# A change to a kernel

A Trainium2 kernel in raw Bass. Each change is traced through the code before it is run; then its result is given, and at the end why.

## The kernel

This version passes the check below. Parts that the changes do not touch are left out, as marked.

~~~python
import concourse.bass as bass
from concourse import mybir
from contextlib import ExitStack
from itertools import count
def gnn_layers_kernel(nc, x, src, dst, edge_attr, W, bias, coeffs, paths, out):
    fp32, bf16, fp16 = mybir.dt.float32, mybir.dt.bfloat16, mybir.dt.float16
    i32, u32 = mybir.dt.int32, mybir.dt.uint32
    ALU, ACT, AX = mybir.AluOpType, mybir.ActivationFunctionType, mybir.AxisListType
    ds = bass.ds
    P = 128
    N, D = x.shape
    E = edge_attr.shape[0]
    NP = coeffs.shape[0]
    U = 32
    EPS = 1e-5
    C = -(-N // P)
    assert C % 2 == 0
    LAST = N - (C - 1) * P
    K = D // P
    T = 7
    S4 = 4
# ... lines 22 to 38 stand in the diff
    LATE = 14
# ... lines 40 to 45 stand in the diff
    DEG_A = 6
    CW = C * P
    AW = CW + M
# ... lines 49 to 54 stand in the diff
    BANK = 512
    FIELDS = [1, 3, 2]
    WORDS = [NP, -(-NP // 3), PG // 2]
# ... lines 58 to 69 stand in the diff
        for n in sizes:
            at.append(at[-1] + n)
        return at
    def tiles_before(cut):
        return offsets([b - a for a, b in cut])
    ctx = ExitStack()
    with ctx:
        def sb(name, shape, dt):
            return ctx.enter_context(nc.sbuf_tensor(name, shape, dt))
        def sem(name):
# ... lines 80 to 90 stand in the diff
            def __init__(self, mem):
                self.mem, self.at = mem, 0
            def take(self, words):
                self.at += words
                return self.mem[:, self.at - words:self.at]
        in_x2, in_x1, in_q = Carve(x2_mem), Carve(x1_mem), Carve(q_mem)
        w_rows = in_x2.take(K * D).rearrange("p (k n) -> p k n", k=K)
        wT = in_x2.take(K * D).rearrange("p (k n) -> p k n", k=K)
        h1 = in_x2.take(D)
        h1T = in_x2.take(D)
        key_hot = in_x2.take(RING * KW // 2).bitcast(bf16).rearrange("p (r n) -> p r n", r=RING)
        iota_h = in_x2.take(KW // 2).bitcast(fp16)
# ... lines 103 to 118 stand in the diff
        shift = in_x1.take(C)
        deg = in_x1.take(C)
        dis = in_x1.take(C)
        deg_max = in_x1.take(1)
        deg_max_all = in_x1.take(1)
        deg_max_i = in_x1.take(1).bitcast(i32)
        stats2 = in_x1.take(6)
# ... lines 126 to 136 stand in the diff
        minus_row = spare.take(COLS)
        src_row = spare.take(COLS)
        tmp_c = spare.take(COLS)
        keys = spare.take(TI)
        in_window = spare.take(TI)
        clamped = spare.take(TI)
        keys_next = spare.take(TI)
        span = spare.take(2 * SIDES)
        span_all = spare.take(2 * SIDES)
# ... lines 146 to 151 left out
        after_counts.at = max(after_counts.at, spare.at)
# ... lines 153 to 163 left out
        before = laid[:, 3, :]
        first = laid[:, 4, :]
# ... lines 166 to 171 left out
        dst_rel = sb("dst_rel", [P, COLS], fp32)[:, :]
        src_cols = sb("src_cols", [P, COLS], i32)[:, :]
        src_now = sb("src_now", [P, TI], i32)
        iota_f = sb("iota_f", [P, M], fp32)
        shift_w = sb("shift_w", [P, WINDOWS], fp32)
        base_f = sb("base_f", [P, SIDES], fp32)
        meta = sb("meta", [P, SIDES + ITEMS + 1], i32)
        n_kept = meta[0:1, SIDES + ITEMS:SIDES + ITEMS + 1]
        coef = sb("coef", [P, NP], fp32)
        packed = sb("packed", [1, sum(WORDS)], i32)
        zeros_b = sb("zeros_b", [1, BANK], bf16)
# ... lines 183 to 194 stand in the diff
        key_sums = [psum[:, s * BANK:s * BANK + KW] for s in range(2)]
        MIX = 4
        x_in, idx_in, w_in, small_in = sem("x_in"), sem("idx_in"), sem("w_in"), sem("small_in")
        pads_set, iota_done, ident_done = sem("pads_set"), sem("iota_done"), sem("ident_done")
        consts_ready, zeros_set, countsT_init = sem("consts_ready"), sem("zeros_set"), sem("countsT_init")
        span_ready, span_reduced, meta_ready = sem("span_ready"), sem("span_reduced"), sem("meta_ready")
        v_chain, a_chain0, a_chain1, g_chain = sem("v_chain"), sem("a_chain0"), sem("a_chain1"), sem("g_chain")
        var_ready, root_ready = sem("var_ready"), sem("root_ready")
        norm_ready, h1_ready, h1_transposed = sem("norm_ready"), sem("h1_ready"), sem("h1_transposed")
        h1T_ready, w_transposed, wT_ready = sem("h1T_ready"), sem("w_transposed"), sem("wT_ready")
        hw_summed, hw_saved, rows_ready = sem("hw_summed"), sem("hw_saved"), sem("rows_ready")
        hots_ready, hots_used = sem("hots_ready"), sem("hots_used")
        counts_b_ready, deg_max_ready, deg_max_known = sem("counts_b_ready"), sem("deg_max_ready"), sem("deg_max_known")
        parts_in = [sem(f"part{i}_ready") for i in range(PARTS)]
        rest_ready = sem("rest_ready")
        degrees_ready, countsT_cleared = sem("degrees_ready"), sem("countsT_cleared")
        counts_added, keys_ready, key_step = sem("counts_added"), sem("keys_ready"), sem("key_step")
        g_ready, agg_summed, y_ready = sem("g_ready"), sem("agg_summed"), sem("y_ready")
        xs_ready, h2_ready = sem("xs_ready"), sem("h2_ready")
        h2_stored = [sem(f"h2_stored{i}") for i in range(2)]
# ... lines 215 to 221 stand in the diff
        idx_copied, out_added = sem("idx_copied"), sem("out_added")
        paths_in, place_rows_ready, places_ready = sem("paths_in"), sem("place_rows_ready"), sem("places_ready")
        paths_ready, path_step = sem("paths_ready"), sem("path_step")
        pool_steps, vector_steps = sem("pool_steps"), sem("vector_steps")
        def agg_bank(c):
            return c if c < AHEAD else 4 + c % 4
        def group(turn, s):
            return turn * TURN + TURN + s + 1
        def group_before(turn, s):
            return turn * TURN + s + 1
        def item_turns(eng, item, turns, body, bases=False):
            at = None
            if bases:
                at = [eng.value_load(meta[0:1, ds(item * S4 + s, 1)], min_val=0, max_val=N) for s in range(S4)]
            far = eng.value_load(meta[0:1, ds(item + SIDES, 1)], min_val=0, max_val=N - 1)
            with eng.Fori(0, (far >> 5) + 1) as window:
                turn = eng.snap(turns, min_val=0, max_val=ITEMS * WINDOWS - 1)
                body(window, turn, at)
                eng.reg_add(turns, turns, 1)
        def keep_rows(eng, rows, at, window):
            for s in range(S4):
                eng.reg_mov(rows[s], at[s] + window * M)
                eng.reg_alu(rows[s], rows[s], N, ALU.min)
# ... lines 245 to 251 left out
        def unpack(eng, word, field, fields, base):
            r = eng.alloc_register(f"offset{next(unpacked)}")
            if field:
                eng.reg_alu(r, word, base ** field, ALU.python_divide)
                word = r
            if field < fields - 1:
                eng.reg_alu(r, word, base, ALU.python_mod)
            return eng.snap(r, donate=True, min_val=0, max_val=base - U)
# ... lines 260 to 268 stand in the diff
            sp.dma_start(path_vals[0:NP, 4:5], coeffs.rearrange("(n a) -> n a", a=1)).then_inc(paths_in, 16)
            sp.dma_start(path_cols_i[0:NP, :], paths).then_inc(paths_in, 16)
            sp.dma_start(path_rows_i, paths.rearrange("(a n) c -> a (n c)", a=1).broadcast_to([P, NP * 3])).then_inc(paths_in, 16)
            sp.wait_ge(meta_ready, 1)
            turn_count = counter(sp, "sp_turn")
            def load(item, turn):
                for j in range(2):
                    at = tiles_before(CUT[j])
                    sp.wait_ge(multiplied, group_before(turn, j * G + G - 1))
# ... lines 278 to 302 stand in the diff
            pool.wait_ge(pads_set, 1)
            nc.gpsimd.memset(dst_i, NOWHERE).then_inc(pads_set, 1)
# ... lines 305 to 311 stand in the diff
            nc.gpsimd.affine_select(out=ident, in_=ident, compare_op=ALU.not_equal, fill=1.0, base=0,
                                    pattern=[[-1, P]], channel_multiplier=1).then_inc(ident_done, 1)
            nc.gpsimd.memset(first_row, 0.0).then_inc(g_chain, 1)
            pool.wait_ge(g_chain, 2)
            nc.gpsimd.memset(first_row[0:1, :], 1.0).then_inc(zeros_set, 1)
            pool.wait_ge(zeros_set, 1)
            nc.gpsimd.memset(zeros_b[:, :], 0.0)
            nc.gpsimd.memset(acc[:, :], 0.0).then_inc(zeros_set, 1)
            nc.gpsimd.memset(countsT[:, 0:C // 2, :], 0.0).then_inc(countsT_cleared, 1)
            pool.wait_ge(span_ready, 1)
            nc.gpsimd.partition_all_reduce(span_all, span, P, bass.bass_isa.ReduceOp.max).then_inc(span_reduced, 1)
            pool.wait_ge(zeros_set, 2)
            pool.dma_start(out[N:N + 2 * M, :], acc[0:2 * M, :]).then_inc(out_added, 16)
            pool.wait_ge(meta_ready, 1)
            pool.wait_ge(consts_ready, 4)
            turn_count = counter(pool, "pool_turn0")
            def key_turn(item, window, turn, sizes):
                at = offsets(sizes)
                n = at[-1]
                cols = ds(item * TI, n)
                pool.sem_clear(key_step)
                nc.gpsimd.tensor_tensor(in_window[:, 0:n], dst_rel[:, cols], shift_w[:, ds(window, 1)].broadcast_to([P, n]),
                                        ALU.subtract).then_inc(key_step, 1)
                pool.wait_ge(key_step, 1)
                nc.gpsimd.tensor_scalar(clamped[:, 0:n], in_window[:, 0:n], 0.0, float(M - 1), ALU.max, ALU.min).then_inc(key_step, 1)
                nc.gpsimd.tensor_tensor(keys_next[:, 0:n], in_window[:, 0:n], src_chunk[:, cols], ALU.add).then_inc(key_step, 1)
# ... lines 338 to 442 left out
            pool.sem_inc(paths_ready, 1)
            for i in range(2):
                pool.wait_ge(h2_stored[i], 16 * (C // 2))
            pool.wait_ge(xs_stored, 16 * C)
            pool.wait_ge(out_added, 16)
            pool.wait_ge(agg_summed, C)
            pool.sem_inc(acc_ready, 1)
            turn_count = counter(pool, "pool_turn")
            newer = [counter(pool, f"pool_newer{s}", N) for s in range(S4)]
            older = [counter(pool, f"pool_older{s}", N) for s in range(S4)]
            def add_rows(s, rows, turn):
                row = pool.snap(rows[s], min_val=0, max_val=N)
                pool.wait_ge(out_added, turn * (16 * S4) + (16 * s + 16))
                if s == 0:
# ... lines 457 to 504 stand in the diff
            def link(ins):
# ... lines 506 to 526 stand in the diff
            link(nc.vector.tensor_scalar(src_chunk, tmp_c.bitcast(i32), float(M), None, ALU.mult))
# ... lines 528 to 544 stand in the diff
            nc.vector.tensor_copy(meta[:, 0:SIDES], base_f[:, :])
            nc.vector.tensor_copy(meta[:, SIDES:SIDES + ITEMS], tmp_c[:, SIDES:SIDES + ITEMS]).then_inc(meta_ready, 1)
            dve.wait_ge(x_in, 32)
            for c in range(C):
                last = nc.vector.bn_stats(stats[:, c, :], xs[:, c, :])
            link(last)
            for c in range(C):
                last = nc.vector.bn_aggr(mv[:, c, :], stats[:, c, :])
# ... lines 553 to 557 left out
            nc.vector.tensor_scalar(shift, shift, -1.0, None, ALU.mult).then_inc(norm_ready, 1)
            dve.wait_ge(consts_ready, 4)
            dve.wait_ge(countsT_init, C)
            dve.sem_inc(hots_ready, TI)
            turn_count = counter(dve, "dve_turn0")
            rows = [counter(dve, f"dve_row{s}") for s in range(S4)]
            def add_counts(s, half, used):
# ... lines 565 to 567 left out
                to = countsT[:, :, ds(row, M)]
                nc.vector.tensor_tensor(to, key_sums[s % 2].rearrange("p (c n) -> p c n", n=M), to,
                                        ALU.add).then_inc(counts_added, 1)
            def key_hot_turn(item, window, turn, at, sizes):
                first = offsets(sizes)
# ... lines 573 to 618 left out
            for c in range(C):
# ... lines 620 to 635 left out
                nc.vector.tensor_scalar(rs2[:, c % 2, 1:2], mv2[:, 0:1], rs2[:, c % 2, 0:1], -1.0, ALU.mult,
                                        ALU.mult).then_inc(xs_ready, 1)
            turn_count = counter(dve, "dve_turn1")
# ... lines 639 to 646 left out
            def product(s, first, tiles, p):
                word = turning[p // CHUNK % 2][p % CHUNK] if p < STEADY else standing[p - STEADY]
                a = unpack(dve, word, 0, 2, D)
                b = unpack(dve, word, 1, 2, D)
                return nc.vector.tensor_tensor(q[s % 2][:, 0:tiles, p % PG, :], x1[:, first:first + tiles, ds(a, U)],
                                               x2[:, first:first + tiles, ds(b, U)], ALU.mult)
            def late_products(s, first, tiles, p):
                if p < NP:
                    with dve.If(kept_n > p):
# ... lines 656 to 692 stand in the diff
                nc.scalar.activation(countsT[:, c, :], acc[:, 0:1].broadcast_to([P, AW]), ACT.Copy).then_inc(countsT_cleared, 1)
            act.wait_ge(ident_done, 1)
            act.wait_ge(countsT_cleared, 1 + C - C // 2)
            for c in range(C):
                nc.scalar.activation(countsT[:, c, c * P:(c + 1) * P], ident, ACT.Copy).then_inc(countsT_init, 1)
            for k in range(K):
                act.wait_ge(w_transposed, k + 1)
                nc.scalar.activation(wT[:, k, :], ps[4 + k % 2], ACT.Copy).then_inc(wT_ready, 1)
# ... lines 701 to 706 left out
            turn_count = counter(act, "act_turn0")
            def save_features(c):
                act.wait_ge(hw_summed, c + 1)
                to = hw[:, c, :] if isinstance(c, int) else hw[:, ds(c, 1), :].rearrange("p c d -> p (c d)")
                nc.scalar.activation(to, ps[7], ACT.Copy).then_inc(hw_saved, 1)
            def normalise(c):
                act.wait_ge(h1_transposed, c + 1)
                nc.scalar.activation(h1, xs[:, ds(c, 1), :].rearrange("p c d -> p (c d)"), ACT.Relu,
                                     bias=shift[:, ds(c, 1)], scale=rstd[:, ds(c, 1)]).then_inc(h1_ready, 1)
# ... lines 716 to 719 left out
            def row_hot_turn(item, window, turn, sizes):
                first = offsets(sizes)
# ... lines 722 to 755 left out
            for c in range(C):
                rows = P if c < C - 1 else LAST
                act.wait_ge(agg_summed, c + 1)
                nc.scalar.activation(y[:, c % 2, :], ps[agg_bank(c)], ACT.Relu, scale=dis[:, c:c + 1]).then_inc(y_ready, 1)
# ... lines 760 to 762 left out
                if c >= 2:
                    act.wait_ge(h2_stored[c % 2], 16 * (c // 2))
                nc.scalar.activation(h2[:, c % 2, :], xs[:, c, :], ACT.Relu, bias=rs2[:, c % 2, 1:2],
                                     scale=rs2[:, c % 2, 0:1]).then_inc(h2_ready, 1)
                act.dma_start(out[c * P:c * P + rows, :], xs[0:rows, c, :]).then_inc(xs_stored, 16)
                act.wait_ge(h2_ready, c + 1)
                act.dma_start(h2_dram[c * P:c * P + rows, :], h2[0:rows, c % 2, :]).then_inc(h2_stored[c % 2], 16)
            act.wait_ge(paths_ready, 1)
            slots = [act.alloc_register(f"slots_{n}") for n in range(WORDS[2])]
            act.load(slots, packed[0:1, WORDS[0] + WORDS[1]:sum(WORDS)])
            act.sem_inc(a_chain1, 4)
            turn_count = counter(act, "act_turn1")
            def distances(item, window, turn, n):
                act.wait_ge(a_chain1, turn * 4 + 4)
                nc.scalar.activation(rel[:, 0, 0:n], dst_rel[:, ds(item * TI, n)], ACT.Identity, scale=-1.0).then_inc(a_chain1, 1)
                act.wait_ge(a_chain1, turn * 4 + 5)
# ... lines 779 to 799 stand in the diff
                            n = p - (NP - PG)
                            sums = psum[:, ds(unpack(act, slots[n // 2], n % 2, 2, NP * U), U)]
                        last = nc.scalar.activation(S[:, p * U:(p + 1) * U], sums, ACT.Copy, scale=coef[:, p:p + 1])
                    last.then_inc(saved, 1)
            def save_mixed(turn):
# ... lines 805 to 829 stand in the diff
            pe.wait_ge(zeros_set, 2)
            pe.sem_inc(counts_added, 1)
            pe.sem_inc(h1_transposed, 1)
            pe.sem_inc(h1T_ready, 1)
            nc.tensor.matmul(ps[7], acc[:, 0:P], acc[:, :], start=True, stop=True).then_inc(hw_summed, 1)
            nc.tensor.matmul(key_sums[1], acc[:, 0:P], acc[:, 0:KW], start=True, stop=True).then_inc(hots_used, TI)
            pe.wait_ge(ident_done, 1)
            pe.wait_ge(w_in, 16)
            for k in range(K):
                if k >= 2:
                    pe.wait_ge(wT_ready, k - 1)
                for o in range(K):
                    last = nc.tensor.transpose(ps[4 + k % 2][:, o * P:(o + 1) * P], w_rows[:, o, k * P:(k + 1) * P], ident)
                last.then_inc(w_transposed, 1)
# ... lines 844 to 846 left out
            turn_count = counter(pe, "pe_turn0")
            def transpose_features(c):
                pe.wait_ge(h1_ready, c + 1)
                pe.wait_ge(h1T_ready, c + 1)
                for k in range(K):
                    last = nc.tensor.transpose(ps[6][:, k * P:(k + 1) * P], h1[:, k * P:(k + 1) * P], ident)
                last.then_inc(h1_transposed, 1)
            def multiply_features(c):
# ... lines 855 to 857 left out
                for k in range(K):
                    last = nc.tensor.matmul(ps[7], h1T[:, k * P:(k + 1) * P], wT[:, k, :], start=False, stop=(k == K - 1))
# ... lines 860 to 884 left out
            def aggregate(counts, features):
# ... lines 886 to 899 left out
                for c in range(AHEAD, C):
                    if c >= AHEAD + 4:
                        pe.wait_ge(y_ready, c - 3)
                    for m in range(C):
                        last = add(c, m)
                    last.then_inc(agg_summed, 1)
# ... lines 906 to 910 left out
            turn_count = counter(pe, "pe_turn1")
            for g in range(G):
                last = nc.tensor.matmul(ps[g], zeros_b[:, 0:P], zeros_b[:, :], start=True, stop=True)
            last.then_inc(summed, TURN)
            nc.tensor.matmul(ps[MIX], zeros_b[:, 0:P], zeros_b[:, :], start=True, stop=True).then_inc(mixed, 1)
# ... lines 916 to 918 left out
            pe.wait_ge(x1_in[0], 16 * TB)
            for n in range(12):
                nc.tensor.matmul(ps[5][0:M, 0:COLS], iota_f[:, :], dst_rel, start=True, stop=True)
            def mix(g):
                if g == 0:
                    nc.tensor.matmul(ps[MIX], zeros_b[:, 0:P], zeros_b[:, :], start=True, stop=True)
                for p in range(g * PG, (g + 1) * PG):
                    at = unpack(pe, segs[p // 3], p % 3, 3, D)
                    last = nc.tensor.matmul(ps[MIX][:, ds(at, U)], ident, S[:, p * U:(p + 1) * U], start=False, stop=True,
# ... lines 928 to 935 stand in the diff
                for t in range(max(b - a for a, b in cut)):
# ... lines 937 to 965 stand in the diff
                pe.wait_ge(saved, total * G + (g + 1))
                mix(g)
_INS = ["x", "src", "dst", "edge_attr_512", "L0_gnn_W", "L0_gnn_b", "L1_gnn_path_coeffs", "L1_gnn_path_indices"]
def kernel(**inputs):
    import numpy as _np
    import concourse.bacc as _bacc
# ... lines 972 to 975 left out
    for name in _INS:
        a = _np.ascontiguousarray(inputs[name])
        arrays[f"in_{name}"] = a
        args.append(nc.dram_tensor(f"in_{name}", a.shape, _mybir.dt.from_np(a.dtype), kind="ExternalInput").ap())
    n, d = arrays["in_x"].shape
    args.append(nc.dram_tensor("out_0", (n + 64, d), _mybir.dt.float32, kind="ExternalOutput").ap())
# ... lines 982 to 984 left out
~~~

## The check

Each version is built for the chip and then run in the instruction-level simulator with its race detector on. The run must end, and the outputs must be finite and agree with the reference within bounds. A version can fail by a data race, a semaphore race, a deadlock, NaN or inf, wrong values, a read of memory that it has not written, or a refusal by the build. The simulator fills memory that was never written with NaN and refuses most reads of bytes that still belong to an earlier tile.

## Change 1, to the kernel above

~~~diff
--- before.py
+++ after.py
@@ -22,17 +22,20 @@
     M = P // S4
     TI = S4 * T
     TB = TI // 2
-    ITEMS = -(-E // (P * TI))
-    FULL = E // (P * T)
-    TAIL = E - FULL * P * T
+    FULL = E // (P * TI)
+    ITEMS = FULL + 1
     SIDES = S4 * ITEMS
-    assert FULL == SIDES - 2 and 0 < TAIL <= P
-    COLS = FULL * T + 2
-    AT_LAST = (ITEMS - 1) * TI
-    TL = 2 * T + 1
-    NORMAL, LAST_ITEM = [T, T, T, T], [T, T, 1, 1]
+    SF = S4 * FULL
+    TL = 4
+    REST = E - FULL * P * TI
+    TR, TAIL = divmod(REST - (S4 - 1) * P * TL, P)
+    AT_LAST = FULL * TI
+    AT_REST = AT_LAST + (S4 - 1) * TL
+    COLS = AT_REST + TR + 1
+    NORMAL, LAST_ITEM = [T] * S4, [TL] * (S4 - 1) + [TR + 1]
+    assert TL // 2 <= TR < TL and TAIL > 0
     CUT = [[(0, 4), (0, 4), (0, 3), (0, 3)], [(4, 7), (4, 7), (3, 7), (3, 7)]]
-    CUT_LAST = [(0, T), (0, T), (0, 1)]
+    CUT_LAST = [[(0, TL // 2)] * S4, [(TL // 2, n) for n in LAST_ITEM]]
     WINDOWS = N // M + 2
     G = 4
     PG = NP // G
@@ -40,6 +43,7 @@
     SURE = NP - LATE
     assert SURE > (G - 1) * PG
     TURN = 2 * G
+    ORDER, ORDER_END = [0, 1, 3, 2], [0, 1, 2, 3]
     RING = 2 * T
     ROWS_A = 5
     LATER = 4
@@ -49,6 +53,7 @@
     KW = C * M
     AWAY = 4096
     EXACT = 256
+    EARLY = 3
     PARTS = 3
     AHEAD = 4
     NOWHERE = 8192
@@ -58,12 +63,19 @@
     CHUNK = 6
     STEADY = (G - 1) * PG
     assert STEADY % (2 * CHUNK) == 0
-    src_full = src[0:FULL * P * T].rearrange("(b p t) -> p b t", p=P, t=T)
-    dst_full = dst[0:FULL * P * T].rearrange("(b p t) -> p b t", p=P, t=T)
-    src_tail = src[FULL * P * T:E].rearrange("(p t) -> p t", t=1)
-    dst_tail = dst[FULL * P * T:E].rearrange("(p t) -> p t", t=1)
-    edge_full = edge_attr[0:FULL * P * T, :].rearrange("(b p t) d -> p b (t d)", p=P, t=T)
-    edge_tail = edge_attr[FULL * P * T:E, :]
+    def by_partition(edges):
+        a, b, c = FULL * P * TI, FULL * P * TI + (S4 - 1) * P * TL, E - TAIL
+        return [edges[0:a].rearrange("(b p t) -> p b t", p=P, t=T), edges[a:b].rearrange("(b p t) -> p b t", p=P, t=TL),
+                edges[b:c].rearrange("(p t) -> p t", t=TR), edges[c:E].rearrange("(p t) -> p t", t=1)]
+    def by_column(mem):
+        return [mem[:, 0:AT_LAST].rearrange("p (b t) -> p b t", t=T), mem[:, AT_LAST:AT_REST].rearrange("p (b t) -> p b t", t=TL),
+                mem[:, AT_REST:AT_REST + TR], mem[0:TAIL, AT_REST + TR:COLS]]
+    LAST_EDGE = FULL * P * TI
+    edge_full = edge_attr[0:LAST_EDGE, :].rearrange("(b p t) d -> p b (t d)", p=P, t=T)
+    edge_last = [edge_attr[LAST_EDGE + s * P * TL:LAST_EDGE + (s + 1) * P * TL, :].rearrange("(p t) d -> p (t d)", t=TL)
+                 for s in range(S4 - 1)]
+    edge_last.append(edge_attr[E - TAIL - P * TR:E - TAIL, :].rearrange("(p t) d -> p (t d)", t=TR))
+    edge_tail = edge_attr[E - TAIL:E, :]
     h2_dram = nc.dram_tensor("h2_rows", (N, D), fp32).ap()
     def offsets(sizes):
         at = [0]
@@ -80,11 +92,11 @@
             return ctx.enter_context(nc.semaphore(name))
         x1_mem = sb("x1_mem", [P, TI * D], fp32)
         x2_mem = sb("x2_mem", [P, TI * D], fp32)
-        q_mem = sb("q_mem", [P, 2 * TL * PG * U], fp32)
+        q_mem = sb("q_mem", [P, 2 * TB * PG * U], fp32)
         hot_mem = sb("hot_mem", [P, TI * M], fp32)
         x1 = x1_mem[:, :].rearrange("p (t d) -> p t d", d=D)
         x2 = x2_mem[:, :].rearrange("p (t d) -> p t d", d=D)
-        q = [q_mem[:, s * TL * PG * U:(s + 1) * TL * PG * U].rearrange("p (t n u) -> p t n u", n=PG, u=U)
+        q = [q_mem[:, s * TB * PG * U:(s + 1) * TB * PG * U].rearrange("p (t n u) -> p t n u", n=PG, u=U)
              for s in range(2)]
         hot = hot_mem[:, :].rearrange("p (t n) -> p t n", n=M)
         class Carve:
@@ -103,16 +115,17 @@
         row_hot = [hot_mem[:, s * T * P // 2:(s + 1) * T * P // 2].bitcast(bf16).rearrange("p (t n) -> p t n", n=P)
                    for s in range(2)]
         in_agg, in_hot = Carve(x2_mem), Carve(hot_mem)
-        in_agg.take(2 * 4 * D)
+        in_agg.take(sum(b - a for a, b in CUT[0][0:EARLY]) * D)
         counts_b = in_agg.take(C * CW // 2).bitcast(bf16).rearrange("p (c n) -> p c n", c=C)
         hw = in_x1.take((C + 1) * D).rearrange("p (c n) -> p c n", c=C + 1)
         xs = in_x1.take(C * D).rearrange("p (c n) -> p c n", c=C)
         y = in_x1.take(2 * D).rearrange("p (s n) -> p s n", s=2)
         h2 = in_x1.take(2 * D).rearrange("p (s n) -> p s n", s=2)
         rests = [y[:, 0, :], y[:, 1, :], h2[:, 0, :], h2[:, 1, :]]
-        src_i = in_x1.take(COLS).bitcast(i32)
-        src_f = in_x1.take(COLS)
-        dst_f = in_x1.take(COLS)
+        in_idx = Carve(in_x1.take(3 * COLS))
+        src_i = in_idx.take(COLS).bitcast(i32)
+        src_f = in_idx.take(COLS)
+        dst_f = in_idx.take(COLS)
         stats = in_x1.take(C * 6).rearrange("p (c n) -> p c n", c=C)
         mv = in_x1.take(C * 2).rearrange("p (c n) -> p c n", c=C)
         rstd = in_x1.take(C)
@@ -126,11 +139,9 @@
         mv2 = in_x1.take(2)
         rs2 = in_x1.take(2 * 2).rearrange("p (s n) -> p s n", s=2)
         countsT = in_q.take(C * AW).rearrange("p (c n) -> p c n", c=C)
-        iota_mem = in_q.take(CW)
-        iota_i = iota_mem.bitcast(i32)
         dst_i = in_q.take(COLS).bitcast(i32)
         first_row = in_q.take(P)
-        in_iota = Carve(iota_mem)
+        iota_i = in_x2.take(CW).bitcast(i32)
         spare = Carve(sb("spare", [P, 2740], fp32)[:, :])
         bias_b = spare.take(D)
         src_chunk = spare.take(COLS)
@@ -183,12 +194,13 @@
         rel = sb("rel", [P, 2, TI], fp32)
         S = sb("S", [P, NP * U], fp32)
         acc = sb("acc", [P, D], fp32)
-        in_sums = Carve(S)
-        homes = ([in_hot.take(D // 2) for i in range(TI * M // (D // 2))]
-                 + [in_sums.take(D // 2) for i in range(NP * U // (D // 2))]
-                 + [in_iota.take(D // 2) for i in range(CW // (D // 2))])
-        homes += [in_agg.take(D // 2) for i in range(PARTS * C - len(homes))]
-        assert in_agg.at <= TI * D
+        more = sb("more", [P, 3 * (D // 2)], fp32)[:, :]
+        in_idx.at = 0
+        homes = []
+        for carve in (in_hot, Carve(S[:, :]), in_q, in_idx, Carve(bias_b), Carve(more), in_agg):
+            while carve.at + D // 2 <= carve.mem.shape[1] and len(homes) < PARTS * C:
+                homes.append(carve.take(D // 2))
+        assert len(homes) == PARTS * C
         parts = [[homes[i * C + c].bitcast(bf16) for c in range(C)] for i in range(PARTS)]
         psum = ctx.enter_context(nc.psum_tensor("psum", [P, 8 * BANK], fp32))
         ps = [psum[:, i * BANK:(i + 1) * BANK] for i in range(8)]
@@ -215,7 +227,8 @@
         xs_stored = sem("xs_stored")
         x1_in = [sem(f"x1_in{j}") for j in range(2)]
         x2_in = [sem(f"x2_in{j}") for j in range(2)]
-        x1_last, x2_last = sem("x1_last"), sem("x2_last")
+        x1_last = [sem(f"x1_last{j}") for j in range(2)]
+        x2_last = [sem(f"x2_last{j}") for j in range(2)]
         multiplied, summed = sem("multiplied"), sem("summed")
         hot_ready, saved = sem("hot_ready"), sem("saved")
         mixed, acc_ready = sem("mixed"), sem("acc_ready")
@@ -260,9 +273,9 @@
         block = ctx.enter_context(nc.Block())
         @block.sync
         def _(sp):
-            sp.wait_ge(pads_set, 6)
-            sp.dma_start(dst_i[:, 0:FULL * T].rearrange("p (b t) -> p b t", t=T), dst_full).then_inc(idx_in, 16)
-            sp.dma_start(dst_i[0:TAIL, FULL * T:FULL * T + 1], dst_tail).then_inc(idx_in, 16)
+            sp.wait_ge(pads_set, 5)
+            for to, edges in zip(by_column(dst_i), by_partition(dst)):
+                sp.dma_start(to, edges).then_inc(idx_in, 16)
             sp.dma_start(xs[:, 0:C - 1, :], x[0:(C - 1) * P, :].rearrange("(c p) d -> p c d", p=P)).then_inc(x_in, 16)
             sp.dma_start(xs[0:LAST, C - 1, :], x[(C - 1) * P:N, :]).then_inc(x_in, 16)
             sp.dma_start(w_rows, W.rearrange("(k p) d -> p k d", p=P)).then_inc(w_in, 16)
@@ -278,25 +291,29 @@
                     if j:
                         sp.wait_ge(x1_in[0], turn * (16 * TB) + 16 * TB)
                     for s in range(S4):
-                        if j == 0 and s == 2:
+                        if j == 0 and s == EARLY:
                             sp.wait_ge(agg_summed, C)
-                            for i in range(2):
-                                sp.wait_ge(h2_stored[i], 16 * (C // 2))
                         a, b = CUT[j][s]
                         to = x2_mem[:, (j * TB + at[s]) * D:(j * TB + at[s + 1]) * D]
                         sp.dma_start(to, edge_full[:, ds(item * S4 + s, 1), a * D:b * D].rearrange("p b n -> p (b n)")
                                      ).then_inc(x2_in[j], 16)
-            def load_last(turn):
-                sp.wait_ge(multiplied, group_before(turn, G - 1))
-                for s in range(2):
-                    if s:
-                        sp.wait_ge(multiplied, group_before(turn, TURN - 1))
-                    sp.dma_start(x2_mem[:, s * T * D:(s + 1) * T * D], edge_full[:, FULL - 2 + s, :]).then_inc(x2_last, 16)
-                sp.dma_start(x2[0:TAIL, 2 * T, :], edge_tail).then_inc(x2_last, 16)
+            def load_last(window, turn):
+                for j in range(2):
+                    at = tiles_before(CUT_LAST[j])
+                    sp.wait_ge(multiplied, group_before(turn, j * G + G - 1))
+                    if j:
+                        sp.wait_ge(x1_last[0], window * (16 * at[-1]) + 16 * at[-1])
+                    for s in range(S4):
+                        a, b = CUT_LAST[j][s]
+                        first = j * TB + at[s]
+                        if j and s == S4 - 1:
+                            sp.dma_start(x2[0:TAIL, first, :], edge_tail).then_inc(x2_last[j], 16)
+                        else:
+                            sp.dma_start(x2_mem[:, first * D:(first + b - a) * D], edge_last[s][:, a * D:b * D]).then_inc(x2_last[j], 16)
             sp.wait_ge(g_ready, 1)
             with sp.Fori(0, ITEMS - 1) as item:
                 item_turns(sp, item, turn_count, lambda window, turn, at: load(item, turn))
-            item_turns(sp, ITEMS - 1, turn_count, lambda window, turn, at: load_last(turn))
+            item_turns(sp, ITEMS - 1, turn_count, lambda window, turn, at: load_last(window, turn))
         @block.gpsimd
         def _(pool):
             nc.gpsimd.memset(xs[96:P, C - 1, :], 0.0).then_inc(pads_set, 1)
@@ -305,7 +322,6 @@
             nc.gpsimd.memset(src_i, 0).then_inc(pads_set, 1)
             nc.gpsimd.memset(path_vals, 0.0).then_inc(pads_set, 1)
             nc.gpsimd.memset(path_cols_i, 0).then_inc(pads_set, 1)
-            nc.gpsimd.memset(base_f[:, SIDES - 1:SIDES], float(N)).then_inc(pads_set, 1)
             nc.gpsimd.iota(iota_i, pattern=[[1, CW]], base=0, channel_multiplier=0).then_inc(iota_done, 1)
             nc.gpsimd.memset(ident, 0.0).then_inc(g_chain, 1)
             pool.wait_ge(g_chain, 1)
@@ -457,48 +473,38 @@
                     pool.wait_ge(acc_ready, turn + 1)
                 pool.sem_inc(pool_steps, 1)
                 pool.dma_start(out[ds(row, M), :], acc[s * M:(s + 1) * M, :], accum_op=ALU.add).then_inc(out_added, 16)
-            def gather(now, tiles, first, landed):
+            def gather(j, tiles, landed):
                 for t in tiles:
-                    pool.indirect_dma_start(x1[:, t, :], None, h2_dram[:, :],
-                                            bass.IndirectOffsetOnAxis(ap=now[:, t - first:t - first + 1].bitcast(u32), axis=0)
-                                            ).then_inc(landed, 16)
-            def gather_turn(item, window, turn, at):
+                    now = src_now[:, j * TB + t:j * TB + t + 1].bitcast(u32)
+                    pool.indirect_dma_start(x1[:, j * TB + t, :], None, h2_dram[:, :],
+                                            bass.IndirectOffsetOnAxis(ap=now, axis=0)).then_inc(landed, 16)
+            def gather_turn(item, window, turn, at, cuts, landed):
+                col = item * TI
                 for j in range(2):
-                    now = src_now[:, j * TB:(j + 1) * TB]
+                    n = tiles_before(cuts[j])[-1]
                     pool.wait_ge(multiplied, group_before(turn, j * G))
-                    nc.gpsimd.tensor_copy(now, src_cols[:, ds(item * TI + j * TB, TB)]).then_inc(idx_copied, 1)
+                    nc.gpsimd.tensor_copy(src_now[:, j * TB:j * TB + n], src_cols[:, ds(col, n)]).then_inc(idx_copied, 1)
+                    col = col + n
                     pool.wait_ge(idx_copied, turn * 2 + j + 1)
                     pool.wait_ge(multiplied, group_before(turn, j * G + G - 1))
                     pool.sem_inc(pool_steps, 1)
-                    gather(now, range(j * TB, j * TB + TB // 2), j * TB, x1_in[j])
+                    gather(j, range(0, n // 2), landed[j])
                     add_rows(2 * j, older, turn)
-                    gather(now, range(j * TB + TB // 2, (j + 1) * TB), j * TB, x1_in[j])
+                    gather(j, range(n // 2, n), landed[j])
                     add_rows(2 * j + 1, older, turn)
                 for s in range(S4):
                     pool.reg_mov(older[s], newer[s])
                 keep_rows(pool, newer, at, window)
-            def gather_last(window, turn, at):
-                now = src_now[:, 0:TL]
-                for j in range(2):
-                    pool.wait_ge(multiplied, group_before(turn, j * G + G - 1))
-                nc.gpsimd.tensor_copy(now, src_cols[:, AT_LAST:AT_LAST + TL]).then_inc(idx_copied, 2)
-                pool.wait_ge(idx_copied, turn * 2 + 2)
-                pool.sem_inc(pool_steps, 1)
-                gather(now, range(TL), 0, x1_last)
-                for s in range(S4):
-                    add_rows(s, older, turn)
-                for s in range(S4):
-                    pool.reg_mov(older[s], newer[s])
-                keep_rows(pool, newer, at, window)
             with pool.Fori(0, ITEMS - 1) as item:
-                item_turns(pool, item, turn_count, lambda w, turn, at: gather_turn(item, w, turn, at), bases=True)
-            item_turns(pool, ITEMS - 1, turn_count, lambda w, turn, at: gather_last(w, turn, at), bases=True)
+                item_turns(pool, item, turn_count, lambda w, turn, at: gather_turn(item, w, turn, at, CUT, x1_in), bases=True)
+            item_turns(pool, ITEMS - 1, turn_count, lambda w, turn, at: gather_turn(ITEMS - 1, w, turn, at, CUT_LAST, x1_last),
+                       bases=True)
             total = pool.snap(**all_turns(turn_count))
             for s in range(S4):
                 add_rows(s, older, total)
-            for s in range(S4 - 1):
+            for s in range(S4):
                 add_rows(s, newer, total + 1)
-            pool.wait_ge(out_added, total * (16 * S4) + (16 * (2 * S4 - 1) + 16))
+            pool.wait_ge(out_added, total * (16 * S4) + (16 * (2 * S4) + 16))
         @block.vector
         def _(dve):
             chain = [0]
@@ -506,21 +512,21 @@
                 chain[0] += 1
                 ins.then_inc(v_chain, 1)
                 dve.wait_ge(v_chain, chain[0])
-            def sides(ap):
-                return ap[:, 0:FULL * T].rearrange("p (b t) -> p b t", t=T)
+            def reduce_sides(to, columns, op):
+                nc.vector.tensor_reduce(to[:, 0:SF], by_column(columns)[0], AX.X, op)
+                nc.vector.tensor_reduce(to[:, SF:SIDES - 1], by_column(columns)[1], AX.X, op)
+                return nc.vector.tensor_reduce(to[:, SIDES - 1:SIDES], columns[:, AT_REST:COLS], AX.X, op)
             dve.wait_ge(iota_done, 1)
             nc.vector.tensor_copy(iota_h, iota_i[:, 0:KW]).then_inc(consts_ready, 1)
             nc.vector.tensor_scalar(shift_w[:, :], iota_i[:, 0:WINDOWS], float(M), None, ALU.mult).then_inc(consts_ready, 1)
             nc.vector.tensor_copy(iota_f[:, :], iota_i[:, 0:M]).then_inc(consts_ready, 1)
-            dve.wait_ge(idx_in, 64)
+            dve.wait_ge(idx_in, 128)
             link(nc.vector.tensor_copy(dst_f, dst_i))
             link(nc.vector.tensor_scalar(tmp_c, dst_f, -1.0, None, ALU.mult))
-            nc.vector.tensor_reduce(span[:, 0:FULL], sides(tmp_c), AX.X, ALU.max)
-            nc.vector.tensor_copy(span[:, FULL:FULL + 2], tmp_c[:, FULL * T:COLS])
+            reduce_sides(span[:, 0:SIDES], tmp_c, ALU.max)
             link(nc.vector.tensor_scalar(dst_i.bitcast(fp32), dst_f, float(NOWHERE), None, ALU.is_lt))
             link(nc.vector.tensor_tensor(tmp_c, dst_i.bitcast(fp32), dst_f, ALU.mult))
-            nc.vector.tensor_reduce(span[:, SIDES:SIDES + FULL], sides(tmp_c), AX.X, ALU.max)
-            nc.vector.tensor_copy(span[:, SIDES + FULL:2 * SIDES], tmp_c[:, FULL * T:COLS]).then_inc(span_ready, 1)
+            reduce_sides(span[:, SIDES:2 * SIDES], tmp_c, ALU.max).then_inc(span_ready, 1)
             nc.vector.tensor_copy(src_f, src_i)
             dve.wait_ge(span_ready, 1)
             link(nc.vector.tensor_scalar(tmp_c.bitcast(i32), src_i, 7, None, ALU.arith_shift_right))
@@ -528,17 +534,20 @@
             nc.vector.scalar_tensor_tensor(src_row, src_chunk, float(-P // M), src_f, ALU.mult, ALU.add)
             nc.vector.scalar_tensor_tensor(minus_row, src_chunk, float(P // M), src_f, ALU.mult, ALU.subtract).then_inc(consts_ready, 1)
             by_item = [ap[:, 0:AT_LAST].rearrange("p (i c) -> p i c", c=TI) for ap in (src_cols, src_i)]
-            for j in range(2):
-                at = tiles_before(CUT[j])
-                for s in range(S4):
-                    a, b = CUT[j][s]
-                    nc.vector.tensor_copy(by_item[0][:, :, j * TB + at[s]:j * TB + at[s + 1]], by_item[1][:, :, s * T + a:s * T + b])
-            nc.vector.tensor_copy(src_cols[:, AT_LAST:COLS], src_i[:, AT_LAST:COLS])
+            last_item = [ap[:, AT_LAST:COLS].rearrange("p (i c) -> p i c", i=1) for ap in (src_cols, src_i)]
+            for (to, cols), cuts, sizes in ((by_item, CUT, NORMAL), (last_item, CUT_LAST, LAST_ITEM)):
+                first, n = offsets(sizes), 0
+                for cut in cuts:
+                    for s, (a, b) in enumerate(cut):
+                        nc.vector.tensor_copy(to[:, :, n:n + b - a], cols[:, :, first[s] + a:first[s] + b])
+                        n += b - a
             dve.wait_ge(span_reduced, 1)
-            link(nc.vector.tensor_scalar(base_f[:, 0:SIDES - 1], span_all[:, 0:SIDES - 1], -1.0, None, ALU.mult))
-            nc.vector.tensor_tensor(sides(dst_rel), sides(dst_f),
-                                    base_f[:, 0:FULL].rearrange("p (b t) -> p b t", t=1).broadcast_to([P, FULL, T]), ALU.subtract)
-            nc.vector.tensor_tensor(dst_rel[:, FULL * T:COLS], dst_f[:, FULL * T:COLS], base_f[:, FULL:SIDES], ALU.subtract)
+            link(nc.vector.tensor_scalar(base_f[:, :], span_all[:, 0:SIDES], -1.0, None, ALU.mult))
+            for first, end, t, col in ((0, SF, T, 0), (SF, SIDES - 1, TL, AT_LAST), (SIDES - 1, SIDES, TR + 1, AT_REST)):
+                n = end - first
+                to, at = (ap[:, col:col + n * t].rearrange("p (b t) -> p b t", t=t) for ap in (dst_rel, dst_f))
+                nc.vector.tensor_tensor(to, at, base_f[:, first:end].rearrange("p (b t) -> p b t", t=1).broadcast_to([P, n, t]),
+                                        ALU.subtract)
             link(nc.vector.tensor_tensor(tmp_c[:, 0:SIDES], span_all[:, SIDES:2 * SIDES], base_f[:, :], ALU.subtract))
             link(nc.vector.tensor_reduce(tmp_c[:, SIDES:SIDES + ITEMS],
                                          tmp_c[:, 0:SIDES].rearrange("p (i s) -> p i s", s=S4), AX.X, ALU.max))
@@ -656,37 +665,38 @@
                         late_products(s, first, tiles, p + 2)
                         for m in range(p, min(p + 2, NP)):
                             product(s, first, tiles, m)
-            def product_slot(turn, s, first, tiles, done):
-                g = s % G
+            def product_slot(turn, s, block, first, tiles):
                 dve.wait_ge(summed, group(turn, s - 2))
                 dve.sem_inc(vector_steps, 1)
-                if g == G - 1:
+                if block == G - 1:
                     late_products(s, first, tiles, SURE)
-                for p in range(g * PG, min((g + 1) * PG, SURE)):
+                for p in range(block * PG, min((block + 1) * PG, SURE)):
                     last = product(s, first, tiles, p)
-                    if p < STEADY and p % CHUNK == 0:
+                    if p < STEADY and p % CHUNK == CHUNK // 2:
                         load_pairs(p // CHUNK + 1)
-                last.then_inc(multiplied, done)
+                last.then_inc(multiplied, 1)
             load_pairs(0)
             def product_turn(window, turn, at):
                 for j in range(2):
                     dve.wait_ge(x1_in[j], turn * (16 * TB) + 16 * TB)
                     dve.wait_ge(x2_in[j], turn * (16 * S4) + 16 * S4)
-                    for g in range(G):
-                        product_slot(turn, j * G + g, j * TB, TB, 1)
+                    for g, block in enumerate(ORDER):
+                        product_slot(turn, j * G + g, block, j * TB, TB)
             def product_last(window, turn, at):
-                dve.wait_ge(x1_last, window * (16 * TL) + 16 * TL)
-                dve.wait_ge(x2_last, window * 48 + 48)
-                for g in range(G):
-                    product_slot(turn, g, 0, TL, 1 if g < G - 1 else 1 + G)
+                for j in range(2):
+                    n = tiles_before(CUT_LAST[j])[-1]
+                    dve.wait_ge(x1_last[j], window * (16 * n) + 16 * n)
+                    dve.wait_ge(x2_last[j], window * (16 * S4) + 16 * S4)
+                    for g, block in enumerate(ORDER if j == 0 else ORDER_END):
+                        product_slot(turn, j * G + g, block, j * TB, n)
             with dve.Fori(0, ITEMS - 1) as item:
                 item_turns(dve, item, turn_count, product_turn)
             item_turns(dve, ITEMS - 1, turn_count, product_last)
         @block.scalar
         def _(act):
             act.wait_ge(pads_set, 3)
-            act.dma_start(src_i[:, 0:FULL * T].rearrange("p (b t) -> p b t", t=T), src_full).then_inc(idx_in, 16)
-            act.dma_start(src_i[0:TAIL, FULL * T:FULL * T + 1], src_tail).then_inc(idx_in, 16)
+            for to, edges in zip(by_column(src_i), by_partition(src)):
+                act.dma_start(to, edges).then_inc(idx_in, 16)
             act.dma_start(bias_b, bias.rearrange("(a n) -> a n", a=1).broadcast_to([P, D])).then_inc(small_in, 16)
             act.wait_ge(zeros_set, 2)
             for c in range(C // 2, C):
@@ -779,21 +789,21 @@
                 nc.scalar.activation(rel[:, 1, 0:n], rel[:, 0, 0:n], ACT.Identity,
                                      bias=shift_w[:, ds(window, 1)]).then_inc(a_chain1, 1)
                 act.wait_ge(a_chain1, turn * 4 + 6)
-            def destinations(cut, j, sizes, turn, inc, done):
+            def destinations(cut, j, sizes, turn):
                 at, first = tiles_before(cut), offsets(sizes)
                 hots = hot[:, j * TB:j * TB + at[-1], :]
                 for s in range(len(cut)):
                     for t in range(*cut[s]):
                         k = first[s] + t
                         last = nc.scalar.activation(hots[:, at[s] + t - cut[s][0], :], iota_f[:, :], ACT.Abs, bias=rel[:, 1, k:k + 1])
-                last.then_inc(a_chain1, inc)
-                act.wait_ge(a_chain1, turn * 4 + (7 + j if inc == 1 else 8))
-                nc.scalar.activation(hots, hots, ACT.Relu, scale=-1.0, bias=1.0).then_inc(hot_ready, done)
-            def save(turn):
+                last.then_inc(a_chain1, 1)
+                act.wait_ge(a_chain1, turn * 4 + (7 + j))
+                nc.scalar.activation(hots, hots, ACT.Relu, scale=-1.0, bias=1.0).then_inc(hot_ready, 1)
+            def save(turn, slots_done):
                 act.wait_ge(mixed, turn + 1)
-                for g in range(G):
-                    act.wait_ge(summed, group_before(turn, G + g))
-                    for p in range(g * PG, (g + 1) * PG):
+                for block in range(G):
+                    act.wait_ge(summed, group_before(turn, G + slots_done[block]))
+                    for p in range(block * PG, (block + 1) * PG):
                         if p < SURE:
                             sums = psum[:, p * U:(p + 1) * U]
                         else:
@@ -805,25 +815,19 @@
                 act.wait_ge(mixed, turn + 2)
                 act.wait_ge(out_added, turn * (16 * S4) + (16 * S4 + 16))
                 nc.scalar.activation(acc[:, :], ps[MIX], ACT.Copy).then_inc(acc_ready, 1)
-            def sum_turn(item, window, turn):
-                distances(item, window, turn, TI)
+            def sum_turn(item, window, turn, cuts, sizes):
+                distances(item, window, turn, sum(sizes))
                 for j in range(2):
                     act.wait_ge(summed, group_before(turn, j * G + G - 1))
-                    destinations(CUT[j], j, NORMAL, turn, 1, 1)
+                    destinations(cuts[j], j, sizes, turn)
                     if j == 0:
-                        save(turn)
-                save_mixed(turn)
-            def sum_last(window, turn):
-                distances(ITEMS - 1, window, turn, TL)
-                act.wait_ge(summed, group_before(turn, TURN - 1))
-                destinations(CUT_LAST, 0, LAST_ITEM, turn, 2, 2)
-                save(turn)
+                        save(turn, [0, 1, G - 1, G - 1])
                 save_mixed(turn)
             with act.Fori(0, ITEMS - 1) as item:
-                item_turns(act, item, turn_count, lambda w, turn, at: sum_turn(item, w, turn))
-            item_turns(act, ITEMS - 1, turn_count, lambda w, turn, at: sum_last(w, turn))
+                item_turns(act, item, turn_count, lambda w, turn, at: sum_turn(item, w, turn, CUT, NORMAL))
+            item_turns(act, ITEMS - 1, turn_count, lambda w, turn, at: sum_turn(ITEMS - 1, w, turn, CUT_LAST, LAST_ITEM))
             total = act.snap(**all_turns(turn_count))
-            save(total)
+            save(total, ORDER_END)
             save_mixed(total)
         @block.tensor
         def _(pe):
@@ -928,8 +932,8 @@
                                             skip_group_check=True)
                 if g == G - 1:
                     last.then_inc(mixed, 1)
-            def sum_slot(turn, s, cut, first, begin, end, done):
-                g, at = s % G, tiles_before(cut)
+            def sum_slot(turn, s, block, cut):
+                j, at = s // G, tiles_before(cut)
                 pe.wait_ge(multiplied, group(turn, s))
                 if s == 0:
                     pe.wait_ge(saved, turn * G + G)
@@ -937,29 +941,22 @@
                     for side, (a, b) in enumerate(cut):
                         if t < b - a:
                             k = at[side] + t
-                            last = nc.tensor.matmul(ps[g][side * M:(side + 1) * M, :], hot[:, first + k, :],
+                            last = nc.tensor.matmul(ps[block][side * M:(side + 1) * M, :], hot[:, j * TB + k, :],
                                                     q[s % 2][:, k, :, :].rearrange("p n u -> p (n u)"),
-                                                    start=(begin and t == 0), stop=(end and t == b - a - 1))
-                last.then_inc(summed, done)
-            def sum_turn(window, turn, at):
+                                                    start=(j == 0 and t == 0), stop=(j == 1 and t == b - a - 1))
+                last.then_inc(summed, 1)
+            def sum_turn(turn, cuts, orders):
                 for j in range(2):
                     pe.wait_ge(hot_ready, turn * 2 + (j + 1))
-                    for g in range(G):
-                        sum_slot(turn, j * G + g, CUT[j], j * TB, j == 0, j == 1, 1)
+                    for g, block in enumerate(orders[j]):
+                        sum_slot(turn, j * G + g, block, cuts[j])
                         if j == 0:
                             if g == 0:
                                 pe.wait_ge(acc_ready, turn + 1)
                             mix(g)
-            def sum_last(window, turn, at):
-                pe.wait_ge(hot_ready, turn * 2 + 2)
-                for g in range(G):
-                    sum_slot(turn, g, CUT_LAST, 0, True, True, 1 if g < G - 1 else 1 + G)
-                    if g == 0:
-                        pe.wait_ge(acc_ready, turn + 1)
-                    mix(g)
             with pe.Fori(0, ITEMS - 1) as item:
-                item_turns(pe, item, turn_count, sum_turn)
-            item_turns(pe, ITEMS - 1, turn_count, sum_last)
+                item_turns(pe, item, turn_count, lambda w, turn, at: sum_turn(turn, CUT, [ORDER, ORDER]))
+            item_turns(pe, ITEMS - 1, turn_count, lambda w, turn, at: sum_turn(turn, CUT_LAST, [ORDER, ORDER_END]))
             total = pe.snap(**all_turns(turn_count))
             pe.wait_ge(acc_ready, total + 1)
             for g in range(G):
~~~

### Trace

**Step 1. The diff, hunk by hunk.**
- Constants: `FULL`, `TL`, `TR`, `TAIL`, `AT_REST`, `COLS`, `LAST_ITEM`, `CUT_LAST`. The last item now has four sides and two halves.
- `ORDER`, `ORDER_END`, `EARLY`: order of product blocks, and x2 sides loaded early.
- Views of `src`, `dst`, `edge_attr` in four pieces.
- `q_mem` shrinks from 15 to 14 tiles; `in_agg` starts after 11 tiles; `in_idx` is a carve; `iota_i` moves to `in_x2`.
- `homes` of `parts`: hot, S, rest of `in_q`, `in_idx`, `bias_b`, new `more`, `in_agg`.
- Semaphores: `x1_last`, `x2_last` become pairs; `pads_set` 6 to 5; `idx_in` 64 to 128.
- SP: `load` drops its `h2_stored` waits; `load_last` is rewritten.
- Pool: the `base_f` memset goes; gathers are unified; the final `newer` adds run four times.
- DVE: spans, `src_cols`, `dst_rel`, block order, `load_pairs` trigger, `product_last`.
- ACT: index loads, `destinations`, `save`. PE: `sum_slot`, `sum_turn`.

**Step 2. The numbers.** The old assert `FULL == SIDES - 2 and 0 < TAIL <= P` gives E = (4·ITEMS − 2)·896 + TAIL. The new `REST` is 1792 + TAIL, and minus 3·128·4 = 1536 that leaves 256 + TAIL. So TR = 2 and TAIL is unchanged; an old TAIL of 128 would give TR = 3, TAIL = 0 and fail the new assert `TAIL > 0`. A build that gets on therefore has TR = 2, `LAST_ITEM` = [4, 4, 4, 3], `COLS` = AT_LAST + 15. `CUT_LAST[0]` is 2+2+2+2 = 8 tiles and `CUT_LAST[1]` is 2+2+2+1 = 7.

**Step 3. Space.** D = 512 from `edge_attr_512`, and PG = 16 if PG·U fills a bank. `in_x2` holds 5120 + 7·KW + KW/2 + CW words. With C = 10 that is 5120 + 2240 + 160 + 1280 = 8800 of 14336. `homes` at C = 10: 3 hot, 8 S, 2 `in_q`, 2 `bias_b`, 3 `more`, 9 `in_agg` make 27, and three more come from `in_idx` if 3·COLS ≥ 768. N and E are not printed, so the assert cannot be settled here, though a `more` of exactly three fits that count. In SBUF, q loses 4096 bytes and `more` adds 3072, so the total falls.

**Step 4. Index loading.** Do the counts fit? Four DMAs per array on two queues make 8·16 = 128, matching `dve.wait_ge(idx_in, 128)`, a full total. `pads_set` now has xs, dst_i, src_i, path_vals, path_cols_i: 5. The waits inside left-out lines cannot be seen.

**Step 5. Spans.** `reduce_sides` writes SF, 3 and 1 columns, all of SIDES. Padding rows hold 8192, which cannot win the minimum and is masked for the maximum. `base_f` is wholly written by the tensor_scalar, which replaces the removed memset. `dst_rel` pieces are 4·FULL·7, 3·4 and 3 columns, reaching COLS.

**Step 6. Early x2 tiles.** Eleven tiles now cover 5632 words: w_rows, wT, h1, h1T and 512 words of key_hot. Can a reader of h1T or key_hot still run? SP waits `g_ready`. The matmul `h1T[...], wT[:, k, :]` reads h1T together with wT, which was already overwritten behind that same wait. key_hot feeds counts, then degrees, then g; the exact chain is in left-out lines. `in_agg` begins at word 5632, and side 3 begins at tile 11 behind `agg_summed, C`. The removed `h2_stored` waits guard `in_x1` memory, which SP's x2 loads in `load` do not write.

**Step 7. Block order.** In ORDER, block 3 sits in slot 2 and uses `q[0]`, whose columns block 0 filled in slot 0 over the same tiles, so skipped late products leave finite values. In `ORDER_END` block 3 uses `q[1]`, filled in slot 5. Turning pairs: chunk order 0 to 7 is kept, and p = 15 loads chunk 3 over chunk 1, already finished. `save` waits slot [0, 1, 3, 3]: block 2 finishes in slot 3 or 2 and block 3 in 2 or 3, both covered. The last save uses [0, 1, 2, 3], right for a turn of the last item.

**Step 8. Tail of Pool.** After the initial 16, each turn adds 64 and the end adds eight DMAs of 16. That makes total·64 + 144, equal to `16 * (2 * S4) + 16`. Each accumulate waits for the one before it, so every increment of `out_added` is ordered.

**Step 9. Last-item loads and products.** `x2_last[j]` gets four DMAs per half: 64 per window, matching `16 * S4`. Tile 20 receives only TAIL rows; the others hold edge data of an earlier normal item, and hot is zero there. DVE waits `window * (16 * n) + 16 * n` with its own n: 128 for `x1_last[0]`, 112 for `x1_last[1]`. These are full totals.

**Step 10. The SP wait in `load_last`.** The code is `at = tiles_before(CUT_LAST[j])` and, under `if j:`, `sp.wait_ge(x1_last[0], window * (16 * at[-1]) + 16 * at[-1])`. At that point j = 1, so at[-1] = 7. Which increments reach `x1_last[0]`? `gather(j, ..., landed[j])` with j = 0 issues range(0, 4) and range(4, 8): eight gathers of 16, so 128 per window. The wait asks for 112 in window 0. In window 1 it asks 224, against 128 + 6·16 = 224. In `load` the same form was exact because both halves of CUT hold TB = 14 tiles.

**Step 11. Is the partial value ordered by anything?** Pool issues four gathers, add_rows(0), four gathers, with no wait on `x1_last[0]` between gathers. add_rows waits on `out_added`, not on the gathers. The Trainium skill's DMA page says that DMAs on one queue finish without order across the 16 engines, and that when transfers in flight share a semaphore, a wait short of the full count can be met by another one's increments. So 112 can be met by any mix of the eight, such as seven complete gathers with any one missing. Different increments can meet the wait.

**Step 12. Does the short wait harm memory?** The x2 loads of half 1 write tiles 14 and up, guarded by `multiplied, group_before(turn, TURN - 1)`. The x1 wait only holds those loads back; DVE makes its own full wait. So values stay right, nothing hangs (112 ≤ 128 and the gap grows in the safe direction), and no data race follows from it. The fault lies in the semaphore alone.

**Step 13. Weighing.** The remaining printed counts agree: `a_chain1` adds four per turn, `hot_ready` two, `idx_copied` two. The short wait on `x1_last[0]` is present on every schedule, at the first window of the last item. An assertion failure on `homes` is possible only through unseen sizes. The forecast is a semaphore race reported at that wait; the doubt is whether the detector treats gathers of one queue as ordered.

Verdict before the run: it fails with a semaphore race (chance of passing: 14 in 100).

### Result

The version failed with a semaphore race.

~~~text
SemaphoreRace: SP (I-197) waits for semaphore $154 x1_last0 >= 112, which can be met by Pool (I-923) (incremented it to 16), Pool (I-926) (incremented it to 32), Pool (I-929) (incremented it to 48), Pool (I-932) (incremented it to 64), Pool (I-951) (incremented it to 80), Pool (I-954) (incremented it to 96), Pool (I-957) (incremented it to 112) and also by Pool (I-926) (incremented it to 32), Pool (I-929) (incremented it to 48), Pool (I-932) (incremented it to 64), Pool (I-951) (incremented it to 80), Pool (I-954) (incremented it to 96), Pool (I-957) (incremented it to 112), Pool (I-960) (incremented it to 128): on hardware the wait may pass after either.
~~~

## Trying a fix

Step 10 found it: in `load_last`, `at[-1]` under `if j:` is 7, half 1's tile count. Window 0 therefore waits for 112 on `x1_last0`, while Pool's eight half-0 gathers reach 128; I-923 or I-960 may be missing. The wait must count all 8 tiles of `CUT_LAST[0]`.

~~~diff
--- before.py
+++ after.py
@@ -303,5 +303,6 @@
                     sp.wait_ge(multiplied, group_before(turn, j * G + G - 1))
                     if j:
-                        sp.wait_ge(x1_last[0], window * (16 * at[-1]) + 16 * at[-1])
+                        n = tiles_before(CUT_LAST[0])[-1]
+                        sp.wait_ge(x1_last[0], window * (16 * n) + 16 * n)
                     for s in range(S4):
                         a, b = CUT_LAST[j][s]
~~~

The wait becomes 128 per window, the full total of the eight gathers. Pool's next half-0 gathers follow `multiplied` from slot 3, which DVE reaches only after its own full wait, so later increments cannot race. The gathers do not depend on the half-1 loads, so no cycle forms, and no space changes. The doubt is a second fault in lines left out or in the early `x2_mem` loads, hidden until now; the printed counts agree. Chance of passing: 84 in 100.

The patched version passed the check.

The run confirms that a wait for the full total, 128 per window, clears the message and that no second fault shows in the check; the patched version was not run on a chip. The patch cures the fault. The half-1 x2 loads now wait for all eight half-0 gathers of the window, where before they waited for a count short of that total. The printed code also allows dropping this wait, since `multiplied` frees those tiles and DVE makes its own full waits; that version was not run.

## Why change 1 failed

The deciding rule is that different increments may not meet one wait: one that the wait does not count, and that can stand in for any part of those it counts, must be ordered after the wait or after the increments that it counts. It comes from the message, and the Trainium skill's DMA page supports it: transfers in flight that share a semaphore can fill a count short of the full one. Before the change, `load_last` made no wait on the gathers, and in `load` both halves hold `TB` tiles, so the `TB` in its wait named the right count there.

On a chip the short wait would likely harm nothing, though this is not run. It only holds back x2 loads whose tiles `sp.wait_ge(multiplied, group_before(turn, j * G + G - 1))` frees, and DVE makes its own full waits before it multiplies. Only the checker objects.

The trace in hindsight. The forecast was right, and by the true cause. Steps 10 and 11 decided it and hold: the first gave the count, the second the mechanism. Step 12 rightly kept the fault to the semaphore. The doubt in step 13, whether gathers of one queue count as ordered, is settled for this wait: the checker does not order their increments. Step 6 rested on left-out lines for the key_hot chain, and step 3 on sizes not printed; the patched version was built and passed, so the `homes` assert held and the check found no fault in the early x2 loads.

To carry over. When a load is cut into halves of unequal size, recount every wait that one half makes on the other half's DMA semaphore with the size of the half that increments it; a count short of the full total can be met by different transfers, unless the transfers are ordered one after another.
